# Sequence loop split between unrolled head and hardware loop, and the ordering of the scaled-output buffer in the FFN tiles

A Trainium2 kernel in raw Bass, reviewed for correctness before it was run.

## The reference

~~~python
import numpy as np
import jax
import jax.numpy as jnp
def _softmax(x, axis=-1):
    return jax.nn.softmax(x, axis=axis)
def _gelu(x):
    return jax.nn.gelu(x, approximate=True)
def _silu(x):
    return jax.nn.silu(x)
def _sigmoid(x):
    return jax.nn.sigmoid(x)
def _layernorm(x, axis=-1, eps=1e-05):
    m = jnp.mean(x, axis=axis, keepdims=True)
    v = jnp.var(x, axis=axis, keepdims=True)
    return (x - m) / jnp.sqrt(v + eps)
def _scatter_add(tgt, idx, src, axis=0):
    return tgt.at[idx].add(src)
def _segment_sum(src, seg, n):
    return jax.ops.segment_sum(src, seg, n)
kernel_name = 'mk_adaln_ffn_d1_seqx_r4_7a4c13'
def setup_inputs(seed: int=0):
    np.random.seed(seed)
    _w = jnp.asarray
    def _rec_inputs():
        import jax
        import jax.numpy as jnp
        _rk = jax.random.key(seed)
        x = 7.22e-05 + 1 * jax.random.normal(jax.random.fold_in(_rk, 1), (32, 256, 256), jnp.float32)
        _lenS = 256 - jax.random.randint(jax.random.fold_in(_rk, 7), (32,), 0, max(1, 256 // 4) + 1, jnp.int32)
        _lenS2 = 256 - jax.random.randint(jax.random.fold_in(_rk, 8), (32,), 0, max(1, 256 // 4) + 1, jnp.int32)
        fside_BxSxS_0 = 4.13588e-05 + 0.999923 * jax.random.normal(jax.random.fold_in(_rk, 11), (32, 256, 256), jnp.float32)
        itok_B_0_5 = jax.random.randint(jax.random.fold_in(_rk, 12), (32,), 0, 6, jnp.int32)
        return (x, fside_BxSxS_0, itok_B_0_5)
    x, fside_BxSxS_0, itok_B_0_5 = _rec_inputs()
    def _L0_cond_setup():
        import jax, jax.numpy as jnp
        import numpy as np
        B, S, D = (8, 256, 256)
        NUM_STAGES = 6
        key = jax.random.key(seed)
        k1, k2, k3, k4, k5 = jax.random.split(key, 5)
        return {'query': jax.random.normal(k1, (B, S, D), dtype=jnp.float32), 'key': jax.random.normal(k2, (B, S, D), dtype=jnp.float32), 'value': jax.random.normal(k3, (B, S, D), dtype=jnp.float32), 'braak_embed': jax.random.normal(k4, (NUM_STAGES, D), dtype=jnp.float32), 'braak_stages': jax.random.randint(k5, (B,), 0, NUM_STAGES, dtype=jnp.int64)}
    _L0_cond_all = _L0_cond_setup()
    _L0_cond_in = {k: v for k, v in _L0_cond_all.items() if k in ('braak_embed',)}
    del _L0_cond_all
    def _L0_ffn_setup():
        import jax, jax.numpy as jnp
        import numpy as np
        B, S, D, F, E, R, K = (1, 128, 256, 1024, 8, 16, 2)
        SCALING = 32.0 / 16.0
        EPS = 1e-06
        def _forward(x, norm_w, w1, w3, w2, gate_w, a1, b1, a3, b3, a2, b2):
            Bq, Sq, Dq = x.shape
            nx = x * jax.lax.rsqrt(jnp.mean(x * x, axis=-1, keepdims=True) + EPS) * norm_w
            t = nx.reshape(-1, Dq)
            probs = jax.nn.softmax(t @ gate_w.T, axis=-1)
            topw, topi = jax.lax.top_k(probs, K)
            topw = topw / jnp.sum(topw, axis=-1, keepdims=True)
            weights = jnp.sum(jax.nn.one_hot(topi, E, dtype=t.dtype) * topw[..., None], axis=1)
            base1 = t @ w1.T
            base3 = t @ w3.T
            h1 = base1[None] + SCALING * jnp.einsum('etr,efr->etf', jnp.einsum('td,erd->etr', t, a1), b1)
            h3 = base3[None] + SCALING * jnp.einsum('etr,efr->etf', jnp.einsum('td,erd->etr', t, a3), b3)
            act = jax.nn.silu(h1) * h3
            out_e = jnp.einsum('etf,df->etd', act, w2) + SCALING * jnp.einsum('etr,edr->etd', jnp.einsum('etf,erf->etr', act, a2), b2)
            out = jnp.einsum('te,etd->td', weights, out_e)
            return out.reshape(Bq, Sq, Dq)
        key = jax.random.key(seed)
        ks = jax.random.split(key, 12)
        w = lambda k, shape: jax.random.normal(k, shape, dtype=jnp.float32) * 0.02
        return {'x': jax.random.normal(ks[0], (B, S, D), dtype=jnp.float32), 'norm_w': jnp.ones((D,), jnp.float32), 'w1': w(ks[1], (F, D)), 'w3': w(ks[2], (F, D)), 'w2': w(ks[3], (D, F)), 'gate_w': w(ks[4], (E, D)), 'a1': w(ks[5], (E, R, D)), 'b1': w(ks[6], (E, F, R)), 'a3': w(ks[7], (E, R, D)), 'b3': w(ks[8], (E, F, R)), 'a2': w(ks[9], (E, R, F)), 'b2': w(ks[10], (E, D, R))}
    _L0_ffn_all = _L0_ffn_setup()
    _L0_ffn_in = {k: v for k, v in _L0_ffn_all.items() if k in ('norm_w', 'w1', 'w3', 'w2', 'gate_w', 'a1', 'b1', 'a3', 'b3', 'a2', 'b2')}
    del _L0_ffn_all
    return {'x': x, 'fside_BxSxS_0': fside_BxSxS_0, 'itok_B_0_5': itok_B_0_5, 'L0_cond_braak_embed': _L0_cond_in['braak_embed'], 'L0_ffn_norm_w': _L0_ffn_in['norm_w'], 'L0_ffn_w1': _L0_ffn_in['w1'], 'L0_ffn_w3': _L0_ffn_in['w3'], 'L0_ffn_w2': _L0_ffn_in['w2'], 'L0_ffn_gate_w': _L0_ffn_in['gate_w'], 'L0_ffn_a1': _L0_ffn_in['a1'], 'L0_ffn_b1': _L0_ffn_in['b1'], 'L0_ffn_a3': _L0_ffn_in['a3'], 'L0_ffn_b3': _L0_ffn_in['b3'], 'L0_ffn_a2': _L0_ffn_in['a2'], 'L0_ffn_b2': _L0_ffn_in['b2']}
def reference(x, fside_BxSxS_0, itok_B_0_5, L0_cond_braak_embed, L0_ffn_norm_w, L0_ffn_w1, L0_ffn_w3, L0_ffn_w2, L0_ffn_gate_w, L0_ffn_a1, L0_ffn_b1, L0_ffn_a3, L0_ffn_b3, L0_ffn_a2, L0_ffn_b2):
    import jax
    import jax.numpy as jnp
    def _L0_cond_ref(query, key, value, braak_embed, braak_stages):
        import jax, jax.numpy as jnp
        import numpy as np
        B, S, D = (8, 256, 256)
        NUM_STAGES = 6
        bias = braak_embed[braak_stages][..., None]
        q = query + bias
        attn = jnp.einsum('bsd,btd->bst', q, key)
        attn = jax.nn.softmax(attn, axis=-1)
        return jnp.einsum('bst,btd->bsd', attn, value)
    def _L0_ffn_ref(x, norm_w, w1, w3, w2, gate_w, a1, b1, a3, b3, a2, b2):
        import jax, jax.numpy as jnp
        import numpy as np
        B, S, D, F, E, R, K = (1, 128, 256, 1024, 8, 16, 2)
        SCALING = 32.0 / 16.0
        EPS = 1e-06
        def _forward(x, norm_w, w1, w3, w2, gate_w, a1, b1, a3, b3, a2, b2):
            Bq, Sq, Dq = x.shape
            nx = x * jax.lax.rsqrt(jnp.mean(x * x, axis=-1, keepdims=True) + EPS) * norm_w
            t = nx.reshape(-1, Dq)
            probs = jax.nn.softmax(t @ gate_w.T, axis=-1)
            topw, topi = jax.lax.top_k(probs, K)
            topw = topw / jnp.sum(topw, axis=-1, keepdims=True)
            weights = jnp.sum(jax.nn.one_hot(topi, E, dtype=t.dtype) * topw[..., None], axis=1)
            base1 = t @ w1.T
            base3 = t @ w3.T
            h1 = base1[None] + SCALING * jnp.einsum('etr,efr->etf', jnp.einsum('td,erd->etr', t, a1), b1)
            h3 = base3[None] + SCALING * jnp.einsum('etr,efr->etf', jnp.einsum('td,erd->etr', t, a3), b3)
            act = jax.nn.silu(h1) * h3
            out_e = jnp.einsum('etf,df->etd', act, w2) + SCALING * jnp.einsum('etr,edr->etd', jnp.einsum('etf,erf->etr', act, a2), b2)
            out = jnp.einsum('te,etd->td', weights, out_e)
            return out.reshape(Bq, Sq, Dq)
        return _forward(x, norm_w, w1, w3, w2, gate_w, a1, b1, a3, b3, a2, b2)
    x = x + _L0_ffn_ref(_L0_cond_ref(x, fside_BxSxS_0, fside_BxSxS_0, L0_cond_braak_embed, itok_B_0_5), L0_ffn_norm_w, L0_ffn_w1, L0_ffn_w3, L0_ffn_w2, L0_ffn_gate_w, L0_ffn_a1, L0_ffn_b1, L0_ffn_a3, L0_ffn_b3, L0_ffn_a2, L0_ffn_b2)
    return x
_drawn_inputs = setup_inputs
def setup_inputs(seed=0):
    import zlib
    import numpy as np
    out = dict(_drawn_inputs(seed))
    spreads = {'L0_ffn_norm_w': (1.0, 0.6)}
    factors = {'L0_ffn_gate_w': 8.0,
     'L0_ffn_a1': 8.0,
     'L0_ffn_b1': 8.0,
     'L0_ffn_a3': 8.0,
     'L0_ffn_b3': 8.0,
     'L0_ffn_a2': 8.0,
     'L0_ffn_b2': 8.0}
    for name, (base, spread) in spreads.items():
        noise = np.random.default_rng([zlib.crc32(name.encode()), seed]).standard_normal(out[name].shape)
        drawn = base * np.exp(spread * noise) if base else spread * noise
        out[name] = jnp.asarray(drawn.astype(out[name].dtype))
    for name, factor in factors.items():
        out[name] = (out[name] * factor).astype(out[name].dtype)
    return out
~~~

## The kernel before

This version passed the check below.

Parts that the change does not touch are left out, as marked.

~~~python
from contextlib import ExitStack
import concourse.bass as bass
from concourse import mybir
from concourse.alu_op_type import AluOpType as ALU
F32 = mybir.dt.float32
F32R = mybir.dt.float32r
BF16 = mybir.dt.bfloat16
I32 = mybir.dt.int32
ACT = mybir.ActivationFunctionType
AXIS = mybir.AxisListType
P = 128
BATCH, S, D = 32, 256, 256
F, E, R = 1024, 8, 16
STAGES = 6
ER = E * R
SC = S // P
DC = D // P
FC = F // P
TILE = 512
KT = TILE // P
TILES = BATCH * S // TILE
COLS = BATCH * SC
SCALING = 32.0 / 16.0
EPS = 1e-06
RING = 4
GROUP = 4
GCOLS = GROUP * SC
RSQRT_SEED = float(0x5F3759DF)
def adaln_moe_ffn(nc, x, side, itok, embed, norm_w, w1, w3, w2, gate_w, a1, b1, a3, b3, a2, b2, out):
    ctx = ExitStack()
    with ctx:
        def sem(name):
            return ctx.enter_context(nc.semaphore(name))
        def sems(name, n):
            return [sem(f"{name}{k}") for k in range(n)]
        def sb(stack, name, shape, dt=F32):
            return stack.enter_context(nc.sbuf_tensor(name, shape, dt))
        bank = [ctx.enter_context(nc.psum_tensor(f"bank{k}", [P, 512], F32)) for k in range(8)]
        t_scratch = nc.dram_tensor("t_scratch", [BATCH * P, DC * S], F32, kind="Internal").ap()
        hot_scratch = nc.dram_tensor("hot_scratch", [2, E, COLS, P], BF16, kind="Internal").ap()
        scale_scratch = nc.dram_tensor("scale_scratch", [2, COLS, P], F32, kind="Internal").ap()
# ... lines 42 to 188 left out
        v_lo_ready = sem("v_lo_ready")
        h1_first = sem("h1_first")
        h3_first = sem("h3_first")
        h1_second = sem("h1_second")
        h3_second = sem("h3_second")
        silu_a_ready = sem("silu_a_ready")
        silu_b_ready = sem("silu_b_ready")
        act_a_ready = sem("act_a_ready")
        act_b_ready = sem("act_b_ready")
        act_br_ready = sem("act_br_ready")
        act_s_ready = sem("act_s_ready")
        s_hi_ready = sem("s_hi_ready")
        br_hi_ready = sem("br_hi_ready")
        down_in_ready = sem("down_in_ready")
        down_done = sem("down_done")
        z_in_ready = sem("z_in_ready")
        z_a_ready = sem("z_a_ready")
        z_b_ready = sem("z_b_ready")
        z_ready = sem("z_ready")
        z_hi_ready = sem("z_hi_ready")
        z_lo_ready = sem("z_lo_ready")
        y_ready = sem("y_ready")
        y0_copied = sem("y0_copied")
        y1_copied = sem("y1_copied")
        yT_ready = sem("yT_ready")
        y_scaled_ready = sem("y_scaled_ready")
        out_a_ready = sem("out_a_ready")
        out_b_ready = sem("out_b_ready")
        block = ctx.enter_context(nc.Block())
        def f32(ap):
            return ap.bitcast(F32)
        jobs = []
        def nw_at(c):
            return nw[:, c:c + 1]
        a13_in = (a1_in, a3_in)
        jobs.append(([(128 * (2 * c + w), 128, a13_in[w][:, c * P:(c + 1) * P], ER)
                      for c in range(DC) for w in range(2)],
                     [(256 * c, 256, a13T[0][:, c].rearrange("p w e -> p (w e)"),
                       a13T[1][:, c].rearrange("p w e -> p (w e)"), nw_at(c)) for c in range(DC)]))
        for src, dst in ((w1_in, w1T), (w3_in, w3T)):
            for c in range(DC):
                for j0 in range(0, FC, 4):
                    jobs.append(([(128 * k, 128, src[:, j0 + k, c * P:(c + 1) * P], P) for k in range(4)],
                                 [(0, 512, dst[0][:, c, j0 * P:(j0 + 4) * P],
                                   dst[1][:, c, j0 * P:(j0 + 4) * P], nw_at(c))]))
        for src, dst in ((b1_by_j, b1T), (b3_by_j, b3T)):
            for j0 in range(0, FC, 4):
                jobs.append(([(128 * k, 128, src[:, j0 + k].rearrange("p e r -> p (e r)"), P) for k in range(4)],
                             [(0, 512, dst[0][:, j0 * P:(j0 + 4) * P],
                               dst[1][:, j0 * P:(j0 + 4) * P], SCALING)]))
        for j0 in range(0, FC, 2):
            jobs.append(([(128 * (2 * k + c), 128, w2_in[:, c, j0 + k:F:FC], P)
                          for k in range(2) for c in range(DC)],
                         [(0, 512, w2T[0][:, j0:j0 + 2].rearrange("p j d -> p (j d)"),
                           w2T[1][:, j0:j0 + 2].rearrange("p j d -> p (j d)"), 1.0)]))
        for j0 in range(0, FC, 4):
            jobs.append(([(128 * k, 128, a2_in[:, j0 + k:F:FC], ER) for k in range(4)],
                         [(0, 512, a2T[0][:, j0:j0 + 4].rearrange("p j e -> p (j e)"),
                           a2T[1][:, j0:j0 + 4].rearrange("p j e -> p (j e)"), 1.0)]))
        jobs.append(([(128 * c, 128, b2_in[:, c].rearrange("p e r -> p (e r)"), P) for c in range(DC)],
                     [(0, 256, b2T[0][:, :], b2T[1][:, :], SCALING)]))
        JOBS = len(jobs)
        JOB_STEPS = range(4, 8)
        JOBS_PER_STEP = JOBS // len(JOB_STEPS)
        W_LOADS, SMALL_LOADS = 10, 4
        TILE_LOADS = 16 * 5
        def job_no(i, k):
            return (i - JOB_STEPS[0]) * JOBS_PER_STEP + k
        qT_bank, kT_bank, score_bank, probT_bank, o_bank, gate_bank, row_bank, bias_bank = bank
        w_bank = bank[6:8]
        GATE_STRIDE = 16
        def seq(g, c):
            return 4 * g + c
        def group_of(g, c, lag):
            return g + (c - lag) // GROUP
        HEAD, TAIL = range(0, 8), range(28, 32)
        LOOP = range(8, 12)
        LOOPS = (TAIL[0] - LOOP[0]) // 4
        def tile_no(g, c):
            return 2 * g + c
        def chunk_no(g, c, j=0):
            return 2 * FC * g + FC * c + j
        h1_bank, h3_bank = (bank[0], bank[2]), (bank[1], bank[3])
        y_bank, sa_bank, ba_bank = (bank[4], bank[5]), bank[6], bank[7]
        @block.sync
        def _(sp):
            x_rows = x.rearrange("b (h p) d -> (b h) p d", p=P)
            side_rows = side.rearrange("b (h p) d -> (b h) p d", p=P)
            t_seqs = t_scratch.rearrange("(b p) n -> b p n", p=P)
            out_rows = out.rearrange("b (h p) d -> (b h) p d", p=P)
            def load(g, c, ring_full=True):
                slot, i = c % RING, seq(g, c)
                if ring_full:
                    sp.wait_ge(value_lo_ready, i - RING + 1)
                sp.dma_start(x_in[slot][:, :, :], x_rows[bass.ds(SC * i, SC)].rearrange("k p d -> p k d")
                             ).then_inc(seq_loaded[slot], 16)
                sp.dma_start(kv[slot][:, :, :], side_rows[bass.ds(SC * i, SC)].rearrange("k p d -> p k d")
                             ).then_inc(seq_loaded[slot], 16)
            def store(g, c):
                sp.wait_ge(oT_copied, seq(g, c) + 1)
                sp.dma_start(t_scratch[bass.ds(P * seq(g, c), P), :], oT[c % 2][:, :]
                             ).then_inc(t_stored[c % 2], 16)
            def store_rows(r):
                sp.wait_ge(rows_copied, r + 1)
                cols = bass.ds(GCOLS * r, GCOLS)
                sp.dma_start(hot_scratch[:, :, cols].rearrange("w e c n -> (w e) c n"), hot_rows[:, :]
                             ).then_inc(rows_stored, 16)
                sp.dma_start(scale_scratch[:, cols], scale_rows[:, :]).then_inc(rows_stored, 16)
            def step(g, c):
                if not isinstance(g, int) or c + 3 < BATCH:
                    load(g, c + 3)
                store(g, c - 1)
                if c % GROUP == 3 and c >= 11:
                    store_rows(group_of(g, c, 11))
            load(0, 0, ring_full=False)
            sp.dma_start(gate_in[:, :], gate_w).then_inc(small_loaded, 16)
            sp.dma_start(nw[:, :], norm_w.rearrange("(c p) -> p c", p=P),
                         allow_slow_non_contiguous=True).then_inc(small_loaded, 16)
            sp.dma_start(embed_in[:, :], embed).then_inc(small_loaded, 16)
            sp.dma_start(itok_in[:, :], itok.partition_broadcast(STAGES)).then_inc(small_loaded, 16)
            for c in range(1, RING):
                load(0, c, ring_full=False)
            for c in HEAD[1:]:
                step(0, c)
            with sp.Fori(0, LOOPS) as g:
                for c in LOOP:
                    step(g, c)
            def load_tile(g, c, buffers_used=True):
                par, cols = c % 2, bass.ds(KT * tile_no(g, c), KT)
                if buffers_used:
                    sp.wait_ge(z_lo_ready, tile_no(g, c) - 1)
                sp.dma_start(t_in[par][:, :, :, :].rearrange("p b c s -> p b (c s)"),
                             t_seqs[bass.ds(2 * tile_no(g, c), 2)].rearrange("b p n -> p b n")
                             ).then_inc(tile_loaded[par], 16)
                for w, dst in enumerate((mask1, mask_d)):
                    rows = hot_scratch[w, :, cols].rearrange("e k n -> e (k n)").unsqueeze(1)
                    sp.dma_start(dst[par][:, :], rows.to_broadcast([E, R, TILE])).then_inc(tile_loaded[par], 16)
                for w, dst in enumerate((rho, rstd)):
                    row = scale_scratch[w, cols].rearrange("k n -> (k n)")
                    sp.dma_start(dst[par][:, :], row.partition_broadcast(P)).then_inc(tile_loaded[par], 16)
            def load_x(g, c):
                sp.dma_start(x_out[c % 2][:, :, :],
                             x_rows[bass.ds(KT * tile_no(g, c), KT)].rearrange("k p d -> p k d")
                             ).then_inc(x_loaded[c % 2], 16)
            def store_out(g, c):
                half = KT // 2
                for ready, k in ((out_a_ready, 0), (out_b_ready, half)):
                    sp.wait_ge(ready, tile_no(g, c) + 1)
                    sp.dma_start(out_rows[bass.ds(KT * tile_no(g, c) + k, half)].rearrange("k p d -> p k d"),
                                 x_out[c % 2][:, k:k + half, :]).then_inc(out_stored[c % 2], 16)
            def stored(g, c):
                sp.wait_ge(out_stored[c % 2], 32 * (g + c // 2 + 1))
# ... lines 341 to 345 left out
            load_tile(0, 1, buffers_used=False)
            for c in TAIL:
                step(0, c)
            store(0, BATCH - 1)
# ... lines 350 to 368 left out
        def _(pool):
# ... lines 370 to 374 left out
            nc.gpsimd.iota(rank_key[:, :], pattern=[[-1, E]], base=E, channel_multiplier=0,
                           allow_small_or_imprecise_dtypes=True).then_inc(const_ready, 1)
            nc.gpsimd.iota(stage_id[:, :], pattern=[[0, 1]], base=0, channel_multiplier=1,
                           allow_small_or_imprecise_dtypes=True).then_inc(const_ready, 1)
            def value_low(g, c):
                pool.wait_ge(value_hi_ready, seq(g, c) + 1)
# ... lines 381 to 387 left out
            def step(g, c):
                value_low(g, c)
                if c >= 1:
                    sum_squares(g, c - 1)
            for c in HEAD:
                if c == JOB_STEPS[0]:
                    pool.wait_ge(w_loaded, 16 * W_LOADS)
# ... lines 395 to 399 left out
            with pool.Fori(0, LOOPS) as g:
                for c in LOOP:
                    step(g, c)
            for c in TAIL:
                step(0, c)
            def t_low(g, c):
# ... lines 406 to 412 left out
            def add_residual(g, c):
                half = x_out[c % 2][:, KT // 2:KT, :]
                pool.wait_ge(y_scaled_ready, tile_no(g, c) + 1)
                pool.wait_ge(x_loaded[c % 2], 16 * (g + c // 2 + 1))
                nc.gpsimd.tensor_tensor(half, y_scaled[:, :, :], half, ALU.add).then_inc(out_b_ready, 1)
            t_low(0, 0)
            v_low(0, 0, 0)
# ... lines 420 to 435 left out
        def _(act):
            for dst, src in ((a1_in[:, :], a1.rearrange("e r d -> (e r) d")),
# ... lines 438 to 445 left out
                             (b2_in[:, 1], b2[:, P:D, :].rearrange("e p r -> p e r"))):
                act.dma_start(dst, src).then_inc(w_loaded, 16)
            act.wait_ge(gate_wT_ready, 1)
            for c in range(DC):
                last = nc.scalar.activation(gateT[:, c, :], row_bank[:, c * E:(c + 1) * E], ACT.Copy,
                                            scale=nw_at(c))
            last.then_inc(gate_w_copied, 1)
            def weight_high(i, k):
                n = job_no(i, k)
                act.wait_ge(wT_ready, n + 1)
                for col, cols, hi, lo, scale in jobs[n][1]:
                    last = nc.scalar.activation(hi, w_bank[n % 2][:, col:col + cols], ACT.Copy, scale=scale)
                last.then_inc(w_hi_ready, 1)
            def qk_high(g, c):
                act.wait_ge(qkT_ready, seq(g, c) + 1)
                nc.scalar.activation(qT[c % 2][0][:, :], qT_bank[:, :], ACT.Copy).then_inc(qT_hi_ready, 1)
                nc.scalar.activation(kT[c % 2][0][:, :], kT_bank[:, :], ACT.Copy).then_inc(kT_hi_ready, 1)
            def value_high(g, c):
                act.wait_ge(seq_loaded[c % RING], 32 * (g + c // RING + 1))
                nc.scalar.activation(value[c % 2][0][:, :, :], kv[c % RING][:, :, :], ACT.Copy
                                     ).then_inc(value_hi_ready, 1)
            def exp(g, c):
                act.wait_ge(max_ready, seq(g, c) + 1)
                for h in range(SC):
                    last = nc.scalar.activation(prob[c % 2][:, h, :], score_bank[:, h * S:(h + 1) * S], ACT.Exp,
                                                bias=neg_max[c % 2][:, h:h + 1],
                                                accum_out=row_sum[c % RING][:, h:h + 1])
                last.then_inc(prob_ready, 1)
            def probT_high(g, c):
                act.wait_ge(probT_ready, seq(g, c) + 1)
                nc.scalar.activation(probT[c % 2][0][:, :], probT_bank[:, :], ACT.Copy).then_inc(probT_hi_ready, 1)
            def copy_oT(g, c):
                act.wait_ge(o_ready, seq(g, c) + 1)
                if c >= 2:
                    act.wait_ge(t_stored[c % 2], 16 * (2 * g + c // 2))
                nc.scalar.activation(oT[c % 2][:, :], o_bank[:, :], ACT.Copy).then_inc(oT_copied, 1)
                nc.scalar.activation(oT_sq[c % 2][:, :], o_bank[:, :], ACT.Square).then_inc(oT_squared, 1)
            def exp_gap(r):
                act.wait_ge(gap_ready, r + 1)
                nc.scalar.activation(scales[:, 0, :], g_t[:, :], ACT.Exp).then_inc(rho_ready, 1)
            def copy_rows(r, src, first=False):
                act.wait_ge(rows_ready, r + 1)
                if not first:
                    act.wait_ge(rows_stored, 32 * r)
                nc.scalar.activation(hot_rows[:, :], src[:, 0:P], ACT.Copy)
                nc.scalar.activation(scale_rows[:, :], src[0:2 * GCOLS, P:2 * P], ACT.Copy).then_inc(rows_copied, 1)
            def step(g, c, jobs_here=False):
                exp(g, c)
                if jobs_here:
                    weight_high(c, 0)
                if not isinstance(g, int) or c + 1 < BATCH:
                    qk_high(g, c + 1)
                if jobs_here:
                    weight_high(c, 1)
                value_high(g, c)
                if jobs_here:
                    weight_high(c, 2)
                if c >= 1:
                    copy_oT(g, c - 1)
                if jobs_here:
                    weight_high(c, 3)
                probT_high(g, c)
                if jobs_here:
                    weight_high(c, 4)
                if c % GROUP == 1 and c >= 9:
                    exp_gap(group_of(g, c, 9))
                if c % GROUP == 2 and c >= 10:
                    copy_rows(group_of(g, c, 10), row_bank, first=isinstance(g, int) and c == 10)
            qk_high(0, 0)
            for c in HEAD:
                step(0, c, c in JOB_STEPS)
            with act.Fori(0, LOOPS) as g:
                for c in LOOP:
                    step(g, c)
            def t_high(g, c):
                act.wait_ge(t_scaled_ready, tile_no(g, c) + 1)
                nc.scalar.activation(t_hi[c % 2][:, :, :], t_scaled[:, :, :], ACT.Copy).then_inc(t_hi_ready, 1)
            def v_high(g, c, k):
                act.wait_ge(v_ready, 4 * tile_no(g, c) + k + 1)
                nc.scalar.activation(v_hi[k][:, :], v_full[k][:, :], ACT.Copy).then_inc(v_hi_ready, 1)
            def first_silu(g, c, j):
                act.wait_ge(h1_first, chunk_no(g, c, j) + 1)
                nc.scalar.activation(silu_a[j % 2][:, :], h1_bank[j % 2][:, :], ACT.Silu).then_inc(silu_a_ready, 1)
            def second_silu(g, c, j):
                act.wait_ge(h1_second, chunk_no(g, c, j) + 1)
                nc.scalar.activation(silu_b[:, :], h1_bank[j % 2][:, :], ACT.Silu).then_inc(silu_b_ready, 1)
            def down_high(g, c, j, buffer_used=True):
                n = chunk_no(g, c, j)
                if buffer_used:
                    act.wait_ge(down_done, n - 1)
                act.wait_ge(act_s_ready, n + 1)
                nc.scalar.activation(s_hi[j % 2][:, :], act_s[j % 2][:, :], ACT.Copy).then_inc(s_hi_ready, 1)
                act.wait_ge(act_br_ready, n + 1)
                nc.scalar.activation(br_hi[j % 2][:, :], act_br[j % 2][:, :], ACT.Copy).then_inc(br_hi_ready, 1)
            def z_high(g, c):
                act.wait_ge(z_ready, tile_no(g, c) + 1)
                nc.scalar.activation(z_hi[:, :], z_a[:, :], ACT.Copy).then_inc(z_hi_ready, 1)
            def copy_y0(g, c):
                act.wait_ge(y_ready, tile_no(g, c) + 1)
                nc.scalar.activation(yT[:, 0, :], y_bank[0][:, :], ACT.Copy).then_inc(y0_copied, 1)
            def scale_y(g, c, buffer_used=True):
                act.wait_ge(yT_ready, 2 * tile_no(g, c) + 1)
                act.wait_ge(rt_ready, tile_no(g, c) + 1)
                if buffer_used:
                    act.wait_ge(out_b_ready, tile_no(g, c))
                for k in range(KT // 2, KT):
                    last = nc.scalar.activation(y_scaled[:, k - KT // 2, :], h3_bank[0][:, (k % 2) * D:(k % 2 + 1) * D],
                                                ACT.Copy, scale=rt[c % 2][:, k:k + 1])
                last.then_inc(y_scaled_ready, 1)
            def act_tile(g, c, first=False, last=False):
                v_high(g, c, 0)
                v_high(g, c, 1)
                if first:
                    copy_oT(0, BATCH - 1)
                else:
                    second_silu(g, c - 1, FC - 1)
                    act.wait_ge(h3_second, chunk_no(g, c))
                v_high(g, c, 2)
                v_high(g, c, 3)
                if first:
                    exp_gap(6)
                    copy_rows(6, row_bank)
                else:
                    down_high(g, c - 1, FC - 1)
                first_silu(g, c, 0)
                if not first:
                    z_high(g, c - 1)
                for j in range(1, FC):
                    first_silu(g, c, j)
                    if j == 2 and not first:
                        copy_y0(g, c - 1)
                    second_silu(g, c, j - 1)
                    if j == 3 and first:
                        copy_rows(7, h1_bank[0])
                    if j == 3 and not first:
                        scale_y(g, c - 1)
                    down_high(g, c, j - 1, buffer_used=not (first and j < 3))
                    if j == 2 and first:
                        exp_gap(7)
                    if j == 6 and not last:
                        t_high(g, c + 1)
            for c in TAIL:
                step(0, c)
                if c == BATCH - 2:
                    t_high(0, 0)
            act_tile(0, 0, first=True)
            with act.Fori(0, 7) as g:
                for c in (1, 2):
                    act_tile(g, c)
            end = TILES - 1
            act_tile(0, end, last=True)
            second_silu(0, end, FC - 1)
            down_high(0, end, FC - 1)
            z_high(0, end)
            copy_y0(0, end)
            scale_y(0, end)
        @block.vector
        def _(dve):
            dve.wait_ge(small_loaded, 16 * SMALL_LOADS)
            dve.wait_ge(const_ready, 5)
            nc.vector.tensor_copy(itok_f[:, :], itok_in[:, :]).then_inc(stage_ready, 1)
            dve.wait_ge(stage_ready, 1)
            nc.vector.tensor_scalar(stage_hot[:, :], itok_f[:, :], stage_id[:, 0:1], None, ALU.is_equal
                                    ).then_inc(stage_ready, 1)
            dve.wait_ge(bias_ready, 1)
            nc.vector.tensor_copy(bias[:, :, :].rearrange("p h b -> p (h b)"), bias_bank[:, 0:SC * BATCH]
                                  ).then_inc(bias_copied, 1)
            dve.wait_ge(bias_copied, 1)
            def weight_low(i, k):
                n = job_no(i, k)
                dve.wait_ge(w_hi_ready, n + 1)
                for col, cols, hi, lo, scale in jobs[n][1]:
                    last = nc.vector.scalar_tensor_tensor(lo, w_bank[n % 2][:, col:col + cols], scale, f32(hi),
                                                          ALU.mult, ALU.subtract)
                last.then_inc(w_lo_ready, 1)
            def add_bias(g, c, buffer_used=True):
                if buffer_used:
                    dve.wait_ge(qkT_ready, seq(g, c) - 1)
                dve.wait_ge(seq_loaded[c % RING], 32 * (g + c // RING + 1))
                for h in range(SC):
                    last = nc.vector.tensor_scalar(q[c % 2][:, h, :], x_in[c % RING][:, h, :],
                                                   bias[:, h, bass.ds(seq(g, c), 1)], None, ALU.add)
                last.then_inc(q_ready, 1)
            def qk_low(g, c):
                dve.wait_ge(qT_hi_ready, seq(g, c) + 1)
                nc.vector.tensor_tensor(qT[c % 2][1][:, :], qT_bank[:, :], f32(qT[c % 2][0][:, :]), ALU.subtract)
                dve.wait_ge(kT_hi_ready, seq(g, c) + 1)
                nc.vector.tensor_tensor(kT[c % 2][1][:, :], kT_bank[:, :], f32(kT[c % 2][0][:, :]), ALU.subtract
                                        ).then_inc(qkT_lo_ready, 1)
            def row_max(g, c):
                dve.wait_ge(scores_ready, seq(g, c) + 1)
                nc.vector.tensor_reduce(neg_max[c % 2][:, :], score_bank[:, :].rearrange("p (h t) -> p h t", h=SC),
                                        AXIS.X, ALU.max, negate=True).then_inc(max_ready, 1)
            def probT_low(g, c):
                dve.wait_ge(probT_hi_ready, seq(g, c) + 1)
                nc.vector.tensor_tensor(probT[c % 2][1][:, :], probT_bank[:, :], f32(probT[c % 2][0][:, :]),
                                        ALU.subtract).then_inc(probT_lo_ready, 1)
            def keep_gate(g, c):
                dve.wait_ge(gate_ready, seq(g, c) + 1)
                r = row_sum[c % RING]
                col = SC * (c % GROUP)
                nc.vector.scalar_tensor_tensor(eps_r2[:, :], r[:, :], EPS, r[:, :], ALU.mult, ALU.mult
                                               ).then_inc(eps_ready, 1)
                dve.wait_ge(eps_ready, seq(g, c) + 1)
                halves = gate_bank[:, 0:SC * GATE_STRIDE].rearrange("p (h n) -> p h n", h=SC)
                nc.vector.scalar_tensor_tensor(mean_sq[:, col:col + SC], halves[:, :, E], 1.0 / D,
                                               eps_r2[:, :], ALU.mult, ALU.add)
                nc.vector.tensor_scalar(logits[:, col:col + SC, :], halves[:, :, 0:E], 1.0, None,
                                        ALU.mult).then_inc(gate_read, 1)
            ROUTE_OPS = 30
            def link(r, k, ins):
                ins.then_inc(route_chain, 1)
                dve.wait_ge(route_chain, ROUTE_OPS * r + k)
            def bcast(ap):
                return ap.unsqueeze(2).to_broadcast([P, GCOLS, E])
            rank = rank_key[:, :].unsqueeze(1).to_broadcast([P, GCOLS, E])
            def pick(r, k, best, hot):
                link(r, k, nc.vector.tensor_reduce(best[:, :], g_logits[:, :, :], AXIS.X, ALU.max))
                link(r, k + 1, nc.vector.tensor_tensor(g_key[:, :, :], g_logits[:, :, :], bcast(best[:, :]), ALU.is_equal))
                link(r, k + 2, nc.vector.tensor_tensor(g_key[:, :, :], g_key[:, :, :], rank, ALU.mult))
                link(r, k + 3, nc.vector.tensor_reduce(g_best[:, :], g_key[:, :, :], AXIS.X, ALU.max))
                link(r, k + 4, nc.vector.tensor_tensor(hot[:, :, :], g_key[:, :, :], bcast(g_best[:, :]), ALU.is_equal))
            def route_first(g, c):
                r = group_of(g, c, 6)
                dve.wait_ge(gate_read, GROUP * r + GROUP)
                link(r, 1, nc.vector.tensor_copy(g_logits[:, :, :], logits[:, :, :]))
                link(r, 2, nc.vector.tensor_copy(g_z[:, :], mean_sq[:, :]))
                pick(r, 3, g_top1, g_hot1)
            def route_second(g, c, first=False):
                r = group_of(g, c, 7)
                link(r, 8, nc.vector.scalar_tensor_tensor(g_logits[:, :, :], g_hot1[:, :, :], -3.0e38,
# ... lines 677 to 715 left out
            def step(g, c, jobs_here=False):
# ... lines 717 to 733 left out
                if jobs_here:
                    weight_low(c, 4)
            add_bias(0, 0, buffer_used=False)
            add_bias(0, 1, buffer_used=False)
            qk_low(0, 0)
            for c in HEAD:
                step(0, c, c in JOB_STEPS)
            with dve.Fori(0, LOOPS) as g:
                for c in LOOP:
                    step(g, c)
            def scale_t(g, c, buffer_used=True):
                dve.wait_ge(tile_loaded[c % 2], TILE_LOADS * (g + c // 2 + 1))
                if buffer_used:
                    dve.wait_ge(t_lo_ready, tile_no(g, c))
                for dc in range(DC):
# ... lines 749 to 751 left out
                last.then_inc(t_scaled_ready, 1)
            def load_weight(g, c, buffer_used=True):
                if buffer_used:
                    dve.wait_ge(out_a_ready, tile_no(g, c) - 1)
                    dve.wait_ge(y_scaled_ready, tile_no(g, c) - 1)
# ... lines 757 to 814 left out
            def dve_tile(g, c, first=False, last=False):
# ... lines 816 to 825 left out
                for j in range(1, FC):
# ... lines 827 to 832 left out
                    if j == 5 and not last:
                        scale_t(g, c + 1)
                        load_weight(g, c + 1, buffer_used=not first)
                    down_low(g, c, j - 1)
                    if j == 1 and first:
# ... lines 838 to 843 left out
                    if j == 4 and first:
                        route_weight(0, 38)
                        for k in range(2):
                            dve.wait_ge(t_stored[k], 16 * BATCH // 2)
            for c in TAIL:
                step(0, c)
                if c == BATCH - 2:
                    scale_t(0, 0, buffer_used=False)
                    load_weight(0, 0, buffer_used=False)
            route_rstd(0, 32)
            keep_gate(0, BATCH - 2)
            dve_tile(0, 0, first=True)
            with dve.Fori(0, 7) as g:
                for c in (1, 2):
                    dve_tile(g, c)
            end = TILES - 1
            dve_tile(0, end, last=True)
            second_act(0, end, FC - 1)
            down_low(0, end, FC - 1)
            mask_z(0, end)
            copy_y1(0, end)
            add_residual(0, end)
        @block.tensor
        def _(pe):
            def product(dst, w, x_parts, start, stop, grouped=True):
                (w_hi, w_lo), (x_hi, x_lo) = w, x_parts
                nc.tensor.matmul(dst, w_hi, x_hi, start=start, stop=False, skip_group_check=not grouped)
# ... lines 871 to 874 left out
            ALL = slice(None)
# ... lines 876 to 878 left out
            for h in range(SC):
                last = nc.tensor.matmul(bias_bank[:, h * BATCH:(h + 1) * BATCH], embed_in[:, h * P:(h + 1) * P],
                                        stage_hot[:, :], start=True, stop=True)
            last.then_inc(bias_ready, 1)
            for c in range(DC):
# ... lines 884 to 930 left out
            def gate(g, c, first=False):
# ... lines 932 to 942 left out
                for h in range(SC):
                    col = h * GATE_STRIDE + E
                    last = nc.tensor.matmul(gate_bank[:, col:col + 1], sq_sum[c % 2][:, h * P:(h + 1) * P],
                                            ones[:, :], start=True, stop=True)
                last.then_inc(gate_ready, 1)
            def transpose_rows(r, dst):
# ... lines 949 to 978 left out
            transpose_qk(0, 0)
            for c in HEAD:
                step(0, c, c in JOB_STEPS)
            pe.wait_ge(w_lo_ready, JOBS)
            with pe.Fori(0, LOOPS) as g:
                for c in LOOP:
                    step(g, c)
            for c in TAIL:
                step(0, c)
            def low_rank(g, c):
# ... lines 989 to 994 left out
            def first_expert(g, c, j):
                f = slice(j * P, (j + 1) * P)
                for wT, bT, dst, k, done in ((w1T, b1T, h1_bank[j % 2], 0, h1_first),
# ... lines 998 to 1000 left out
                    if j == 0:
                        pe.wait_ge(v_lo_ready, 4 * tile_no(g, c) + k + 1)
                    product(dst[:, :], at(bT, ALL, f), (v_hi[k][:, :], v_lo[k][:, :]), False, True).then_inc(done, 1)
            def second_expert(g, c, j):
                if j == 0:
# ... lines 1006 to 1008 left out
                for bT, dst, k, done in ((b1T, h1_bank[j % 2], 2, h1_second), (b3T, h3_bank[j % 2], 3, h3_second)):
                    product(dst[:, :], at(bT, ALL, f), (v_hi[k][:, :], v_lo[k][:, :]), False, True, grouped=False
                            ).then_inc(done, 1)
            def down_y(g, c, j):
# ... lines 1013 to 1022 left out
            def finish_y(g, c):
                pe.wait_ge(z_lo_ready, tile_no(g, c) + 1)
                for half in range(DC):
                    last = product(y_bank[half][:, :], at(b2T, ALL, slice(half * P, (half + 1) * P)),
                                   (z_hi[:, :], z_lo[:, :]), False, True)
                last.then_inc(y_ready, 1)
            def transpose_y(g, c):
# ... lines 1030 to 1038 left out
            def pe_tile(g, c, first=False, last=False):
# ... lines 1040 to 1058 left out
                for j in range(1, FC):
# ... lines 1060 to 1088 left out
                    elif j >= 4:
                        down_y(g, c, j - 2)
                        down_z(g, c, j - 2).then_inc(down_done, 1)
            pe_tile(0, 0, first=True)
            with pe.Fori(0, 7) as g:
                for c in (1, 2):
                    pe_tile(g, c)
            end = TILES - 1
            pe_tile(0, end, last=True)
            second_expert(0, end, FC - 1)
            down_y(0, end, FC - 2)
            down_z(0, end, FC - 2).then_inc(down_done, 1)
            down_z(0, end, FC - 1).then_inc(z_in_ready, 1)
            down_y(0, end, FC - 1).then_inc(down_done, 1)
            finish_y(0, end)
            pe.wait_ge(act_b_ready, chunk_no(0, end, FC))
            wait_y_copied(0, end)
            transpose_y(0, end)
_INS = ['x', 'fside_BxSxS_0', 'itok_B_0_5', 'L0_cond_braak_embed', 'L0_ffn_norm_w', 'L0_ffn_w1', 'L0_ffn_w3',
        'L0_ffn_w2', 'L0_ffn_gate_w', 'L0_ffn_a1', 'L0_ffn_b1', 'L0_ffn_a3', 'L0_ffn_b3', 'L0_ffn_a2', 'L0_ffn_b2']
def kernel(**inputs):
# ... lines 1110 to 1114 left out
    for name in _INS:
        a = np.ascontiguousarray(inputs[name])
        arrays[f"in_{name}"] = a
        args.append(nc.dram_tensor(f"in_{name}", a.shape, mybir.dt.from_np(a.dtype), kind="ExternalInput").ap())
    args.append(nc.dram_tensor("out_0", (BATCH, S, D), F32, kind="ExternalOutput").ap())
# ... lines 1120 to 1123 left out
~~~

## The change

The change unrolls four more sequences of the attention phase, so that the first group of routing rows goes through straight-line code and the hardware loop runs four trips instead of five. It also removes a per-tile wait on the Activation engine before it refills `y_scaled`. Inside the tile loop, the chain from the Pool engine's low-part work through the matmuls to the silu already places that refill after the previous residual add. Only the last tile, which has no later low-part work behind it, keeps an explicit wait on `out_b_ready`.

~~~diff
--- before.py
+++ after.py
@@ -260,10 +260,10 @@
         def seq(g, c):
             return 4 * g + c
         def group_of(g, c, lag):
             return g + (c - lag) // GROUP
-        HEAD, TAIL = range(0, 8), range(28, 32)
-        LOOP = range(8, 12)
+        HEAD, TAIL = range(0, 12), range(28, 32)
+        LOOP = range(12, 16)
         LOOPS = (TAIL[0] - LOOP[0]) // 4
         def tile_no(g, c):
             return 2 * g + c
         def chunk_no(g, c, j=0):
@@ -542,13 +542,11 @@
                 nc.scalar.activation(z_hi[:, :], z_a[:, :], ACT.Copy).then_inc(z_hi_ready, 1)
             def copy_y0(g, c):
                 act.wait_ge(y_ready, tile_no(g, c) + 1)
                 nc.scalar.activation(yT[:, 0, :], y_bank[0][:, :], ACT.Copy).then_inc(y0_copied, 1)
-            def scale_y(g, c, buffer_used=True):
+            def scale_y(g, c):
                 act.wait_ge(yT_ready, 2 * tile_no(g, c) + 1)
                 act.wait_ge(rt_ready, tile_no(g, c) + 1)
-                if buffer_used:
-                    act.wait_ge(out_b_ready, tile_no(g, c))
                 for k in range(KT // 2, KT):
                     last = nc.scalar.activation(y_scaled[:, k - KT // 2, :], h3_bank[0][:, (k % 2) * D:(k % 2 + 1) * D],
                                                 ACT.Copy, scale=rt[c % 2][:, k:k + 1])
                 last.then_inc(y_scaled_ready, 1)
@@ -597,8 +595,9 @@
             second_silu(0, end, FC - 1)
             down_high(0, end, FC - 1)
             z_high(0, end)
             copy_y0(0, end)
+            act.wait_ge(out_b_ready, end)
             scale_y(0, end)
         @block.vector
         def _(dve):
             dve.wait_ge(small_loaded, 16 * SMALL_LOADS)
~~~

## The check

The check is the build for the chip, then a run in the instruction-level simulator with its race detector on. The run must end, and the outputs must be finite and agree with the reference within bounds. The ways it can end:

A. it passes
B. a data race: two accesses to the same memory (SBUF, PSUM or DRAM) that nothing orders, a PSUM bank conflict among them
C. a semaphore race: a wait that different increments can meet, or an increment or clear that is not ordered with a wait and can change what the wait sees
D. deadlock or hang: instructions wait on each other for ever, whether the build finds the cycle, the simulator stops, or the run times out
E. NaN or inf turns up in an output or on the way
F. wrong values: finite, but they differ from the reference by more than the check allows
G. a read of memory that was never written or still holds another tile's data, or an access out of bounds
H. the build refuses the kernel: no space, an operand or instruction that the hardware rules do not allow, or a check of the builder such as low-precision accumulation
I. the chip stops the program with an error

## The review, before the run

**1. `y_scaled`, the place that deserves the least trust.** It is a single buffer. ACT writes it in `scale_y`, and Pool reads it in `add_residual`, which waits `y_scaled_ready >= n+1`. That orders read after write. The reverse direction, the write for tile n after the read for tile n-1, was `act.wait_ge(out_b_ready, tile_no(g, c))`, and it now remains only before the last call.

In the loop, `scale_y(g, c - 1)` runs in `act_tile(g, c)` at `j == 3`, so it needs `add_residual(c-2)` finished.
- By then ACT has passed `first_silu(g, c, 0)`, which waits `h1_first`.
- PE increments `h1_first` only after `pe.wait_ge(v_lo_ready, 4 * tile_no(g, c) + k + 1)`, that is, after Pool's `v_low(c, 0)`.
- So the question is whether Pool issues `add_residual(c-2)` before `v_low(c, 0)`. Pool's tile loop is among the omitted lines.

The dependencies narrow that order. `y_scaled` for tile c-2 is produced at `j == 3` of `act_tile(c-1)`, which already needs all four `v_low(c-1, k)`. The input of `t_low(c)` comes later, from `t_high` at `j == 6`. The natural loop body for tiles (1, 2) is therefore `v_low(c, 0..3)`, `add_residual(c-1)` and `t_low(c+1)`. The last two may swap without harm. A later placement would need `add_residual(c-2)`, which does not exist for tile 1.

A completed later Pool compute instruction covers an earlier one. The Trainium skill's "GPSIMD Engine Reference" says each core starts the next instruction after its own share of the previous one, and that completion needs all eight cores. The kernel already uses in-order completion on ACT, DVE and PE through `last.then_inc(...)`.

Last tile: `TILES = 16`, `end = 15`. `scale_y(0, 15)` needs `add_residual(14)`. The most recent `v_low` ACT has seen is tile 15's, which covers only `add_residual(13)`. The new `act.wait_ge(out_b_ready, end)` demands 15 increments, from tiles 0 to 14, exactly what is needed. The first call, for tile 0, has no earlier reader.

`rt` is still guarded by `dve.wait_ge(y_scaled_ready, tile_no(g, c) - 1)`. SP still waits `out_b_ready` before storing. With semaphores that are only raised and waited for with `wait_ge`, as here, removing a wait cannot create a deadlock.

**2. Loop split.** `LOOPS` becomes (28-12)/4 = 4, and sequences 12..27 come from `4 * g + c` with c in 12..15. Every engine keeps its instruction order across sequences.
- `store_rows`: c = 11 gives r = 0 in the head, c = 15 gives r = g+1 = 1..4, and c = 31 gives 5.
- `copy_rows`: r = 0 at c = 10, then 1..4, then 5 at c = 30; 6 and 7 follow in tile 0. `first` becomes true at c = 10 and skips a wait whose value was zero.
- `copy_oT`: the wait `16 * (2 * g + c // 2)` still equals earlier same-parity stores; at c = 10 it is 80, from five stores.
- `load`: `i - RING + 1`, and `32 * (g + c // RING + 1)` in the waits on `seq_loaded`, depend only on the sequence number.
- `route_chain`: `ROUTE_OPS * r + k` follows the same r sequence.

**3. PE's weight wait moved.** `pe.wait_ge(w_lo_ready, JOBS)` now follows sequence 11 instead of 7. `w_bank = bank[6:8]` includes `row_bank`, which the r = 0 row transpose writes for the copy at c = 10, now ahead of that wait. A collision would need DVE or ACT still reading a weight job there.

The jobs end in step 7: JOBS = 20, five per step. DVE's `row_max` for sequence 8 follows `weight_low(7, 4)`. ACT's `exp(8)` waits `max_ready`, and PE's probability transpose depends on that exp. The row transpose also needs routing results DVE produces after step 8. So bank 6 is ordered without the wait. The transposed weights are consumed only in the tile phase, after the wait.

**4. Remaining items.** Shapes, dtypes, PSUM start flags and arithmetic are unchanged. Static integers in `bass.ds` are already used by the tail. `JOB_STEPS` is still 4..7, inside the head, and no new buffer appears.

The remaining doubt is the omitted Pool order.

Chances: A 89%, B 6%, C 1%, D 1%, E 0.5%, F 1%, G 0.5%, H 0.5%, I 0.5%.

Forecast: A

## The result

The version passed the check.

## An earlier try

An earlier version of this change failed with a data race:

~~~text
RaceCondition: Single-core race (core 0)
WRITE(y_scaled) without proper synchronization with prior op READ(y_scaled) which is Pool instruction #171, but this WRITE is only synchronized with Pool instructions through #170.
Prior Instruction I-602 :  PL TensorTensor wait:S[x_loaded0]>=128 out=[dt.float32@x_out0_set+512:[[1024, 128], [1, 512]]] in=[dt.float32@y_scaled_set:[[512, 128], [1, 512]], dt.float32@x_out0_set+512:[[1024, 128], [1, 512]]] op=AluOpType.add  update:S[out_b_ready]++1
Current Instruction I-1458 : ACT Activation wait:S[rt_ready]>=16 out=[dt.float32@y_scaled_set:[[512, 128], [1, 256]]] in=[dt.float32@bank1_set:[[512, 128], [1, 256]], 0, dt.float32@rt1_set+2:[[4, 128], [1, 1]], 0] func=ActivationFunctionType.Copy 
~~~

From that version to this one:

~~~diff
--- before.py
+++ after.py
@@ -590,18 +590,19 @@
             with act.Fori(0, 7) as g:
                 for c in (1, 2):
                     act_tile(g, c)
             end = TILES - 1
             act_tile(0, end, last=True)
             second_silu(0, end, FC - 1)
             down_high(0, end, FC - 1)
             z_high(0, end)
             copy_y0(0, end)
+            act.wait_ge(out_b_ready, end)
             scale_y(0, end)
         @block.vector
         def _(dve):
             dve.wait_ge(small_loaded, 16 * SMALL_LOADS)
             dve.wait_ge(const_ready, 5)
             nc.vector.tensor_copy(itok_f[:, :], itok_in[:, :]).then_inc(stage_ready, 1)
             dve.wait_ge(stage_ready, 1)
             nc.vector.tensor_scalar(stage_hot[:, :], itok_f[:, :], stage_id[:, 0:1], None, ALU.is_equal
                                     ).then_inc(stage_ready, 1)
~~~

## Which parts matter

Each of these was run through the same check:

- the change without its part at lines 264 to 265 (from `HEAD, TAIL = range(0, 8), range(28, 32)`) of the kernel before: passed the check
- the change without its part at lines 546 to 550 (from `def scale_y(g, c, buffer_used=True):`) of the kernel before: passed the check
- the change without its part at lines 601 to 601 (from `scale_y(0, end)`) of the kernel before: failed with a data race ("RaceCondition: Single-core race (core 0) / WRITE(y_scaled) without proper synchronization with prior op READ(y_scaled) which is Pool instruction #171, but this WRITE is only synchronized with Pool instructions through #170. / Prior Instruction I-602 :  PL TensorTensor wait:S[x_loaded0]>=128 out=[dt.float32@x_out0_set+512:[[1024, 128], [1, 512]]] in=[dt.float32@y_scaled_set:[[512, 128], [1, 512]], dt.float32@x_out0_set+512:[[1024, 128], [1, 512]]] op=AluOpType.add  update:S[out_b_ready]++1")

## Why

**The refill of `y_scaled` inside the loop.** `y_scaled` is a single buffer. ACT's `scale_y` for tile n must come after Pool's `add_residual` of tile n-1 has read it.

`scale_y(g, c - 1)` is called at `j == 3` of `act_tile(g, c)`, so tile n is scaled during tile n+1. By then ACT has passed `act.wait_ge(h1_first, chunk_no(g, c, j) + 1)` for chunk 0 of tile n+1. PE reaches that increment only after `pe.wait_ge(v_lo_ready, 4 * tile_no(g, c) + k + 1)`, so Pool's `v_low(n+1, 0)` has completed.

If Pool runs `add_residual(n-1)` before `v_low(n+1, 0)`, the read is covered. Pool's tile loop is left out above. The pass shows that the detector found every refill in the loop ordered.

**The last tile.** `scale_y(0, end)` stands after the loop, with `end = TILES - 1 = 15`, and must follow `add_residual(14)`. There is no tile 16, so no `v_low(16, 0)` can carry the news.

Nor can tile 15's `v_low`. `add_residual` waits `y_scaled_ready`, and for tile 14 that count is raised at `j == 3` of `act_tile(0, end, last=True)`. That point comes after ACT has already needed `v_low(15, 0)`. On Pool, `add_residual(14)` must therefore stand behind `v_low(15, 0)`.

The added `act.wait_ge(out_b_ready, end)` asks for 15 increments, those of tiles 0 to 14. Pool gives one per tile with `.then_inc(out_b_ready, 1)`.

**The runs decide this.** The earlier try lacked only that line, and the run with that part left out failed with the same message, as far as it is printed.
- The reader shows `S[x_loaded0]>=128`. Since `16 * (g + c // 2 + 1)` is 128 for c = 2, g = 6, this is tile 14.
- The writer shows `S[rt_ready]>=16` and `rt1_set+2`, which is tile 15 at k = 2.
- ACT was ordered through Pool #170 and the read is #171, so the missing order was one instruction.

With the wait kept inside `scale_y` beside the added one, the kernel passed as well. The kernel before passed with the wait inside `scale_y` alone, so the removed wait was enough by itself, and at tile 15 it asked for the same 15. The change passes because one explicit wait remains exactly where the implied order ends.

**Small slips, not run.** A wait for `end - 1` would cover only tiles 0 to 13 and leave the same race.

A wait for `end + 1` would hang. ACT's wait stands before `scale_y(0, end)`, and the sixteenth `out_b_ready` comes from `add_residual(15)`. That instruction waits for the `y_scaled_ready` count that `scale_y(0, end)` raises.

**The loop split.** `HEAD` covers 0 to 11, `TAIL` covers 28 to 31, and `LOOPS` is (28 - 12) / 4 = 4, which covers 12 to 27. `seq` and `group_of` give the same numbers as before, for example row group 0 at c = 11 and groups 1 to 4 at c = 15. The new start is a multiple of four, so ring slots and parities keep their places.

At c = 10 `first` is now true and drops a wait for 32 * 0 = 0. The run without this part passed too, so the change to the waits does not need the split. Leaving `LOOP` at `range(8, 12)` with the longer head would run sequences 8 to 11 twice (not run).

**The moved weight wait.** `pe.wait_ge(w_lo_ready, JOBS)` now follows sequence 11. The passing run shows no conflict on `row_bank`, which weight jobs also use.

**Not settled.** The printed code does not show Pool's order, and no run isolates which chain orders the loop's refills. No timing is shown for either half.

## On a chip

By the chain traced above, the loop's refill rests on a later Pool instruction's completion covering an earlier Pool read. The Trainium skill's "GPSIMD Engine Reference" supports this: each core begins the next instruction only after its own share of the previous one, and completion needs all eight cores. No run on a chip is shown.

## The review in hindsight

The forecast was right. The deciding step was the last-tile count: "The most recent `v_low` ACT has seen is tile 15's, which covers only `add_residual(13)`", followed by the finding that the new wait asks for 15 increments. The earlier try and the run without that line confirm it, with tile 14's read and tile 15's write.

For the loop the review relied on a "natural loop body" for Pool and named the omitted order as its remaining doubt, which was fair. One half of that order the review had drawn from printed lines: `add_residual(c-1)` must follow `v_low(c, 0)`, because the `y_scaled_ready` count it waits for is raised only after ACT has passed `first_silu(g, c, 0)`. The other half, `add_residual(c-2)` before `v_low(c, 0)`, had to be inferred, and the pass is consistent with it.

## What to carry to other kernels

When a wait is removed because another chain already implies it, name the signal that carries the order and find which trip it belongs to. If it comes from the next trip's work, the last trip has no such signal and, unless another chain already implies the order, needs its own explicit wait. Count that wait's value against the increments of the earlier trips. Here one missing wait after the loop was a race, although the in-loop wait could go.
